# Rescheduled last stretch: second LayerNorm timing, region padding writes, block-table split, and the additions of the last two groups moved to the vector engine

A Trainium2 kernel in raw Bass, reviewed for correctness before it was run.

## The reference

~~~python
import numpy as np
import jax
import jax.numpy as jnp
def _softmax(x, axis=-1):
    return jax.nn.softmax(x, axis=axis)
def _gelu(x):
    return jax.nn.gelu(x, approximate=True)
def _silu(x):
    return jax.nn.silu(x)
def _sigmoid(x):
    return jax.nn.sigmoid(x)
def _layernorm(x, axis=-1, eps=1e-05):
    m = jnp.mean(x, axis=axis, keepdims=True)
    v = jnp.var(x, axis=axis, keepdims=True)
    return (x - m) / jnp.sqrt(v + eps)
def _scatter_add(tgt, idx, src, axis=0):
    return tgt.at[idx].add(src)
def _segment_sum(src, seg, n):
    return jax.ops.segment_sum(src, seg, n)
kernel_name = 'mk_seq_postln_d1_jaxref_r4_feef26'
def setup_inputs(seed: int=0):
    np.random.seed(seed)
    _w = jnp.asarray
    def _L0_attn_setup():
        import jax, jax.numpy as jnp
        import numpy as np
        B, N, C = (8, 1024, 256)
        key = jax.random.key(seed)
        k1, k2, k3 = jax.random.split(key, 3)
        x = jax.random.normal(k1, (B, N, C), dtype=jnp.float32)
        w_qkv = jax.random.normal(k2, (3 * C, C), dtype=jnp.float32) * C ** (-0.5)
        w_conv1 = jax.random.normal(k3, (C,), dtype=jnp.float32) * C ** (-0.5)
        return {'x': x, 'w_qkv': w_qkv, 'w_conv1': w_conv1}
    _L0_attn_in = _L0_attn_setup()
    def _L0_ffn_setup():
        import jax, jax.numpy as jnp
        import numpy as np
        D = 256
        H = 192
        E = 8
        K = 2
        NS = 2
        ROUTE_SCALE = 1.0
        def _gated_mlp(x, w1, w2):
            h = x @ w1.T
            y, g = jnp.split(h, 2, axis=-1)
            return y * jax.nn.silu(g) @ w2.T
        key = jax.random.key(seed)
        ks = jax.random.split(key, 6)
        s = 0.02
        return {'x': jax.random.normal(ks[0], (2, 256, D), jnp.float32), 'gate_w': jax.random.normal(ks[1], (E, D), jnp.float32) * s, 'W1': jax.random.normal(ks[2], (E, 2 * H, D), jnp.float32) * s, 'W2': jax.random.normal(ks[3], (E, D, H), jnp.float32) * s, 'Ws1': jax.random.normal(ks[4], (2 * NS * H, D), jnp.float32) * s, 'Ws2': jax.random.normal(ks[5], (D, NS * H), jnp.float32) * s}
    _L0_ffn_in = _L0_ffn_setup()
    _d = {'L0_attn_x': _L0_attn_in['x'], 'L0_attn_w_qkv': _L0_attn_in['w_qkv'], 'L0_attn_w_conv1': _L0_attn_in['w_conv1'], 'L0_ffn_gate_w': _L0_ffn_in['gate_w'], 'L0_ffn_W1': _L0_ffn_in['W1'], 'L0_ffn_W2': _L0_ffn_in['W2'], 'L0_ffn_Ws1': _L0_ffn_in['Ws1'], 'L0_ffn_Ws2': _L0_ffn_in['Ws2']}
    _x0 = _d['L0_attn_x']
    _d['L0_attn_x'] = jax.random.normal(jax.random.fold_in(jax.random.key(seed), 1), (2, 2048, 256), dtype=_x0.dtype)
    del _x0
    return _d
def reference(L0_attn_x, L0_attn_w_qkv, L0_attn_w_conv1, L0_ffn_gate_w, L0_ffn_W1, L0_ffn_W2, L0_ffn_Ws1, L0_ffn_Ws2):
    def _L0_attn_ref(x, w_qkv, w_conv1):
        import jax, jax.numpy as jnp
        import numpy as np
        B, N, C = (8, 1024, 256)
        b, n, c = x.shape
        scale = c ** (-0.5)
        qkv = jnp.einsum('bnc,dc->bnd', x, w_qkv)
        q = qkv[..., :c]
        k = qkv[..., c:2 * c]
        v = qkv[..., 2 * c:]
        agent = jnp.einsum('bnc,c->bn', q, w_conv1)
        agent_attn = jax.nn.softmax(jnp.einsum('bn,bnc->bc', agent * scale, k), axis=-1)
        agent_v = jax.nn.softmax(jnp.einsum('bc,bnc->bn', agent_attn, v), axis=-1)
        agent_v = jnp.einsum('bn,bnc->bc', agent_v, v)
        agent_tok = jax.nn.softmax(agent[:, :, None], axis=-1)
        return agent_tok * agent_v[:, None, :]
    def _L0_ffn_ref(x, gate_w, W1, W2, Ws1, Ws2):
        import jax, jax.numpy as jnp
        import numpy as np
        D = 256
        H = 192
        E = 8
        K = 2
        NS = 2
        ROUTE_SCALE = 1.0
        def _gated_mlp(x, w1, w2):
            h = x @ w1.T
            y, g = jnp.split(h, 2, axis=-1)
            return y * jax.nn.silu(g) @ w2.T
        x_shape = x.shape
        xf = x.reshape(-1, D)
        T = xf.shape[0]
        scores = jax.nn.softmax((xf @ gate_w.T).astype(jnp.float32), axis=-1)
        top_vals, top_idx = jax.lax.top_k(scores, K)
        weights = (top_vals * ROUTE_SCALE).astype(x.dtype)
        w_dense = jnp.zeros((T, E), x.dtype).at[jnp.arange(T)[:, None], top_idx].set(weights)
        h = jnp.einsum('td,ehd->teh', xf, W1)
        y, g = jnp.split(h, 2, axis=-1)
        eo = jnp.einsum('teh,edh->ted', y * jax.nn.silu(g), W2)
        z = jnp.einsum('te,ted->td', w_dense, eo)
        z = z + _gated_mlp(xf, Ws1, Ws2)
        return z.reshape(x_shape)
    x = L0_attn_x
    x = _layernorm(x + _L0_attn_ref(x, L0_attn_w_qkv, L0_attn_w_conv1), axis=-1)
    x = _layernorm(x + _L0_ffn_ref(x, L0_ffn_gate_w, L0_ffn_W1, L0_ffn_W2, L0_ffn_Ws1, L0_ffn_Ws2), axis=-1)
    return x
_drawn_inputs = setup_inputs
def setup_inputs(seed=0):
    import zlib
    import numpy as np
    out = dict(_drawn_inputs(seed))
    spreads = {}
    factors = {'L0_ffn_gate_w': 8.0,
     'L0_ffn_W1': 8.0,
     'L0_ffn_W2': 8.0,
     'L0_ffn_Ws1': 2.875,
     'L0_ffn_Ws2': 2.794}
    for name, (base, spread) in spreads.items():
        noise = np.random.default_rng([zlib.crc32(name.encode()), seed]).standard_normal(out[name].shape)
        drawn = base * np.exp(spread * noise) if base else spread * noise
        out[name] = jnp.asarray(drawn.astype(out[name].dtype))
    for name, factor in factors.items():
        out[name] = (out[name] * factor).astype(out[name].dtype)
    return out
~~~

## The kernel before

This version passed the check below.

Parts that the change does not touch are left out, as marked.

~~~python
from contextlib import ExitStack
import numpy as np
import concourse.bass as bass
import concourse.mybir as mybir
F32 = mybir.dt.float32
F32R = mybir.dt.float32r
I32 = mybir.dt.int32
BF16 = mybir.dt.bfloat16
ALU = mybir.AluOpType
ACT = mybir.ActivationFunctionType
AX = mybir.AxisListType
RMAX = bass.bass_isa.ReduceOp.max
RADD = bass.bass_isa.ReduceOp.add
P = 128
B, N, C = 2, 2048, 256
TB = N // P
NT = B * TB
KC = C // P
E, K, H = 8, 2, 192
F = 2 * H
HS = 384
MC = HS // P
G = 4
GT = G * P
NG = NT // G
NP = NG // 2
EPS = 1e-5
NEAREST = 1.5 * 2.0 ** 23
SCALE = float(C) ** -0.5
CAP = B * N + P
BLOCKS = (K * B * N + E * (P - 1)) // P
NBK = -(-BLOCKS // 4) * 4
PAIRS = NBK // 2
IDLE = NBK - K * B * N // P
ROWS = E * CAP + IDLE * P
CX = C + 2 + E
DUMMY = K * B * N
OUTS = DUMMY + NBK * P
HR = H - P
RING = 1536
FULL = 16
FULL_AFTER = 3
PHASES = NG - FULL_AFTER + 3
SEGS = PHASES * E
HIDDEN = 3
LAST = NG - 1
CHUNKS = (2, 0, 1)
HALF = NG - 0.5
BY_BLOCK = PAIRS - 4
# ... lines 50 to 60 left out
def post_norm_layer(nc, x, w_qkv, w_kv_t, w_conv, gate_t, w1_t, w2_t, ws1_t, ws2_t, out):
    rows_in = nc.dram_tensor("rows_in", [ROWS, CX], F32, kind="Internal").ap()
    rows_out = nc.dram_tensor("rows_out", [OUTS, C], F32, kind="Internal").ap()
    with ExitStack() as ctx:
        def sb(name, shape, dt=F32):
            return ctx.enter_context(nc.sbuf_tensor(name, shape, dt))
        def sem(name):
            return ctx.enter_context(nc.semaphore(name))
# ... lines 69 to 79 left out
        with nc.sbuf_tensor("bx", [P, 4, GT], F32R) as bx:
# ... lines 81 to 154 left out
        bank = ctx.enter_context(nc.psum_tensor("bank", [P, 8, 512], F32))
# ... lines 156 to 185 left out
        spare_rows = [work[:, n * 4 * CX:n * 4 * CX + 4 * C].rearrange("p (k j c) -> p k j c", k=K, c=C) for n in range(2)]
        def last_results(n, k):
            return x2[k][:, 2 * n:2 * n + 2, 0:C] if n < 2 else spare_rows[n - 2][:, k]
        tokf = tok[:].rearrange("p b t -> p (b t)")
        bank_x, bank_h = banks[0:2], [bank[:, 2 + 2 * n:4 + 2 * n] for n in range(2)]
        bank_t, bank_y = banks[6], banks[7]
        s_x = [sem(f"x_loaded{n}") for n in range(NG)]
        s_wq, s_wk, s_wv, s_wvt, s_gate = (sem(f"{n}_loaded") for n in ("wq", "wk", "wv", "wv_t", "gate"))
        s_raw = [sem(f"raw_loaded{n}") for n in range(10)]
        s_whi, s_wlo, s_ghi, s_glo = sem("weights_hi"), sem("weights_lo"), sem("gate_hi"), sem("gate_lo")
        s_mem, s_zero, s_set = sem("cleared"), sem("padding_cleared"), sem("constants")
        s_pad = sem("padding_written")
        s_a, s_apsum = sem("conv_spread"), sem("agent_row")
        s_dve, s_pe, s_act = ([sem(f"att{b}_{n}") for b in range(B)] for n in ("vector", "tensor", "scalar"))
# ... lines 200 to 210 left out
        s_newton = [sem(f"ln1_newton{n}") for n in range(4)]
        s_h, s_sg, s_pr = sem("hidden_psum"), sem("silu"), sem("product")
        s_hhi, s_ht = sem("hidden_hi"), sem("hidden")
        s_z = [sem(f"shared_psum{u}") for u in range(2)]
        s_zev = [sem(f"shared_added{u}") for u in range(2)]
        s_tb, s_tbl, s_pack = sem("table_steps"), sem("block_table"), sem("experts_packed")
        s_entry, s_table = sem("block_entries"), sem("table_psum")
        s_ends = sem("ends_of_regions")
        s_same, s_row, s_to = sem("second_choices"), sem("block_rows"), sem("block_places")
        s_ld = [sem(f"rows_loaded{n}") for n in range(4)]
# ... lines 221 to 226 left out
        s_soft = [sem(f"row_{n}") for n in ("denominators", "reciprocals", "exps", "sums", "shares", "seconds")]
        s_got = [sem(f"results_added{q}") for q in range(NG - 2)]
        s_last_in = [[sem(f"last_results{n}_{k}") for k in range(K)] for n in range(4)]
        s_last_x = [sem(f"last_added{k}") for k in range(K)]
        s_bst, s_var, s_std = sem("ln2_sums"), sem("ln2_stats"), sem("ln2_std")
        s_vare, s_rough, s_last = sem("ln2_var_eps"), sem("ln2_rough"), sem("last_tiles_ready")
        s_n = [sem(f"ln2_newton{n}") for n in range(3)]
        s_r = sem("ln2_root_steps")
        s_fine, s_centre = sem("ln2_rstd"), sem("last_centred")
        s_keep, s_given = sem("last_rows_kept"), sem("results_given")
        s_p, s_pshift = sem("ln2_pool_steps"), sem("ln2_pool_shift")
        s_shift = sem("ln2_shift")
        s_fin, s_out, s_tick = sem("ln2_ready"), sem("out_stored"), sem("wait_taken")
        block = ctx.enter_context(nc.Block())
        DVE = ["g_row", "g", "max", "rcp", "col", "lmax", "mrow", "neg", "prcp", "s_row", "s"]
        PE = ["g", "g_spread", "logits", "col", "r", "lmax_t", "lmax_b", "psum", "s_spread", "value"]
        SCALAR = ["exp", "p"]
        def dve(name):
            return 1 + DVE.index(name)
# ... lines 246 to 249 left out
        LN_AHEAD = 2
        EARLY = 10
        DOTS = ([("agent", 0, t) for t in range(TB)] + [("agent", 1, t) for t in range(EARLY)]
                + [("logit", 0, t) for t in range(TB)] + [("agent", 1, t) for t in range(EARLY, TB)]
                + [("logit", 1, t) for t in range(TB)])
        def dot_at(kind, b, t):
            return 1 + DOTS.index((kind, b, t))
        token_bank, max_bank, sum_bank = (banks[5], banks[3]), (banks[6], banks[3]), (banks[7], banks[3])
        NEWTONS = [(0, 2 * G), (2 * G, 4 * G), (4 * G, 5 * G), (5 * G, 6 * G), (6 * G, 7 * G), (7 * G, NT)]
        MEASURED = {19: (0, 0), 20: (0, 1), 21: (1, 0), 22: (1, 1), 24: (2, 0), 25: (2, 1), 27: (3, 0), 28: (3, 1),
                    31: (4, 0), 32: (4, 1), 36: (5, 0)}
        SCALED = {24: 0, 30: 1, 35: 2}
        FINISHED = {25: (0, 0), 26: (0, 1), 27: (1, 0), 28: (1, 1), 31: (2, 0), 32: (2, 1), 33: (3, 0), 34: (3, 1),
                    36: (4, 0), 37: (4, 1)}
        STATS = [(q, h) for q in range(NG) for h in range(2)]
        def newton_of(t):
            return [n for n, (first, last) in enumerate(NEWTONS) if first <= t < last][0]
        def stat_at(q, h):
            return 1 + STATS.index((q, h))
        SPANS = [slice(0, FULL), slice(FULL, NBK)]
        def spread(n, k):
            at, size = n * F, SPANS[n].stop - SPANS[n].start
            return banks[3][:, at + k * size:at + (k + 1) * size]
        def hidden(g, m):
            return MC * g + m
        def buf(g, m):
            return hidden(g, m) % 2
# ... lines 277 to 280 left out
        def shared_bank(g, u):
            return (banks[7], banks[1])[u] if g == LAST else banks[4 + 2 * buf(g, 1) + u]
        def chunk(g, n):
            return CHUNKS[n] if g == LAST else n
        def route_bank(g):
            return banks[7] if g == LAST else banks[2]
        def result(j, b):
            if j >= BY_BLOCK and (b or j == PAIRS - 1):
                return banks[j % 2][:, 0:C]
            return bank_y[:, b * C:(b + 1) * C]
        def pairs(step):
            for j in range(PAIRS + 2):
                step(j, lambda d, j=j: j + d if 0 <= j + d < PAIRS else None)
        def parts(s1, s2, a, b, r):
            return ([s1[:].rearrange("p k f -> p (k f)"), s2[:].rearrange("p m c -> p (m c)")]
                    + [a[:, 2 * n:2 * n + 2].rearrange("p e k f -> p (e k f)") for n in range(4)]
                    + [w[:, 4 * n:4 * n + 4].rearrange("p e c -> p (e c)") for w in (b, r) for n in range(2)])
        HI = parts(ws1hi, ws2hi, w1hi, w2hi, w2rhi)
        LO = parts(ws1lo, ws2lo, w1lo, w2lo, w2rlo)
        PIECES = len(HI)
        DMAS = [1, 1, 2, 2, 2, 2, 1, 1, 2, 2]
        RAW = [ring[n % 3][:, 0:HI[n].shape[1]] for n in range(PIECES)]
        @block.sync
        def _(sp):
            def load_x(q):
                b, t = q * G // TB, q * G % TB
                sp.dma_start(xs[:, q * G:(q + 1) * G, :],
                             x[b].rearrange("(p j) c -> p j c", j=TB)[:, t:t + G, :]).then_inc(s_x[q], 16)
            def room_for(n):
# ... lines 310 to 316 left out
            sp.dma_start(wv, w_qkv[2 * C:3 * C].rearrange("(k p) c -> p k c", p=P)).then_inc(s_wv, 16)
            for q in range(NP, NG):
                load_x(q)
            sp.dma_start(RAW[0].rearrange("p (k f) -> p k f", k=KC),
                         ws1_t.rearrange("(k p) f -> p k f", p=P)).then_inc(s_raw[0], 16)
            sp.dma_start(gatef[:], gate_t.rearrange("(k p) e -> p k e", p=P)).then_inc(s_gate, 16)
            sp.dma_start(RAW[1].rearrange("p (m c) -> p m c", m=MC),
                         ws2_t.rearrange("(m p) c -> p m c", p=P)).then_inc(s_raw[1], 16)
            sp.dma_start(wvt, w_kv_t[:, C:2 * C].rearrange("(k p) c -> p k c", p=P)).then_inc(s_wvt, 16)
# ... lines 326 to 340 left out
            for n in range(IDLE):
                sp.dma_start(rows_in[E * CAP + n * P:E * CAP + (n + 1) * P, :], clear[:]).then_inc(s_pad, 16)
            def load_rows(j):
                if j >= 4:
                    sp.wait_ge(s_bxp, j - 3)
                    sp.wait_ge(s_to, (j - 4) // 2 + 1)
                for b in range(2 * j, 2 * j + width(j)):
                    r = sp.value_load(brow[0:1, b:b + 1], min_val=0, max_val=ROWS - P)
                    sp.dma_start(xq[j // 2 % 2][:, b % 4], rows_in[bass.ds(r, P), :]).then_inc(s_ld[j % 4], 16)
            sp.wait_ge(s_wlo, PIECES)
            for n in range(2):
                sp.wait_ge(s_sc[n], 16 * K * G * ((FULL_AFTER + 1 - n) // 2))
            sp.wait_ge(s_tbl, 1)
            for j in range(4):
                load_rows(j)
            for j in range(4, FULL // 2 - 1):
                load_rows(j)
            sp.wait_ge(s_ends, 1)
            for e in range(E):
                r = sp.value_load(zrow[0:1, e:e + 1], min_val=0, max_val=ROWS - P)
                sp.dma_start(rows_in[bass.ds(r, P), :], clear[:]).then_inc(s_pad, 16)
            load_rows(FULL // 2 - 1)
            for n in range(2):
                sp.wait_ge(s_sc[n], 16 * K * G * NP)
            sp.wait_ge(s_pad, 16 * (IDLE + E))
            sp.wait_ge(s_tbl, 2)
            for j in range(FULL // 2, PAIRS):
                load_rows(j)
            results = rows_out[0:DUMMY].rearrange("(k b p j) c -> k b p j c", k=K, b=B, p=P)
            def load_last(n, closed):
                at = TB - 2 * G + 2 * n
                for m in range(4):
                    sp.wait_ge(s_st[m], stored(m, closed))
                for k in range(K):
                    sp.dma_start(last_results(n, k), results[k, B - 1][:, at:at + 2]).then_inc(s_last_in[n][k], 16)
            def store(t, tiles):
                b, j = t // TB, t % TB
                sp.dma_start(out[b].rearrange("(p j) c -> p j c", j=TB)[:, j:j + tiles, :],
                             xs[:, t:t + tiles, :]).then_inc(s_out, 16)
            def store_groups(groups):
                for q in groups:
                    sp.wait_ge(s_fin, 2 * q + 2)
                    store(q * G, G)
            store_groups(range(3))
            for u in range(2):
                sp.wait_ge(s_zev[u], LAST)
            sp.wait_ge(s_keep, 1)
            for n in range(2):
                load_last(n, closed_pairs(NG - 1))
            store_groups([3])
            load_last(2, closed_pairs(HALF))
            store_groups([4])
            load_last(3, PAIRS)
            store_groups([5, 6])
            sp.wait_ge(s_fin, 2 * NG - 1)
            sp.wait_ge(s_last, 1)
            store(NT - G, 2)
            sp.wait_ge(s_last, 2)
            store(NT - 2, 2)
            sp.wait_ge(s_out, 16 * (NG + 1))
        @block.gpsimd
        def _(pool):
# ... lines 403 to 409 left out
            pool.memset(tri, 1.0)
            pool.memset(clear[:, 0:C], 0.0)
            pool.memset(clear[:, C:CX], float(OUTS)).then_inc(s_mem, 1)
            pool.wait_ge(s_mem, 2)
            pool.affine_select(out=ident[:], in_=ident[:], compare_op=ALU.not_equal, fill=1.0, base=0,
# ... lines 415 to 434 left out
            def low(n):
                pool.wait_ge(s_whi, n + 1)
                size = HI[n].shape[1]
                width = size if n < 6 else 2 * P
                for at in (slice(c, c + width) for c in range(0, size, width)):
                    ins = pool.tensor_tensor(LO[n][:, at], RAW[n][:, at], HI[n][:, at].bitcast(F32), ALU.subtract)
# ... lines 441 to 468 left out
            pool.wait_ge(s_rs, 4)
            for q in range(NG):
                pool.wait_ge(s_slot, q + 1)
                for t in range(G):
                    if t == 2 and 0 < q < NG - 2:
                        rough_rstd(q + 2)
                    for k in range(K):
                        pool.indirect_dma_start(
                            rows_in[0:E * CAP, :], bass.IndirectOffsetOnAxis(slot[:, q * G + t, k:k + 1], 0),
                            x2[q % 2][:, t, :], None).then_inc(s_sc[q % 2], 16)
                if q == 0:
                    rough_rstd(2)
                elif q < 5:
                    low(5 + q)
            results = rows_out[0:DUMMY].rearrange("(k b p j) c -> k b p j c", k=K, b=B, p=P)
            def add_results(q, k):
                if k:
                    pool.wait_ge(s_got[q], 16)
                pool.dma_start(xs[:, q * G:(q + 1) * G, :], results[k, q * G // TB][:, q * G % TB:q * G % TB + G],
                               accum_op=ALU.add).then_inc(s_got[q], 16)
            def rough_rstd2(n):
                first, last = NEWTONS[n]
                tiles = slice(first, last)
                pool.wait_ge(s_var, stat_at(last // G - 1, 1))
                pool.tensor_scalar(ln2[0][:, tiles], mv[:, tiles, 1], EPS, None, ALU.add).then_inc(s_vare, 1)
                pool.wait_ge(s_vare, n + 1)
                pool.tensor_tensor(ln2[1][:, tiles], ln2[0][:, tiles], half[:, 0:last - first], ALU.pow).then_inc(s_rough, 1)
            ADDS = {12: (0, 0), 13: (1, 0), 14: (0, 1), 16: (1, 1), 17: (2, 0), 19: (2, 1), 20: (3, 0), 22: (3, 1), 24: (4, 0),
                    26: (4, 1), 28: (5, 0), 30: (5, 1)}
            ROUGH = {21: 0, 27: 1, 32: 2}
            def scale_and_shift(n):
                tiles, done = slice(*NEWTONS[n]), 5 * (n - HIDDEN)
                mean, var = mv[:, tiles, 0], ln2[0][:, tiles]
                rough, work, fine, shift = (a[:, tiles] for a in ln2[1:])
                pool.wait_ge(s_rough, n + 1)
                pool.tensor_tensor(work, rough, rough, ALU.mult).then_inc(s_p, 1)
                pool.wait_ge(s_p, done + 1)
                pool.tensor_tensor(work, work, var, ALU.mult).then_inc(s_p, 1)
                pool.wait_ge(s_p, done + 2)
# ... lines 508 to 514 left out
            for j in range(PAIRS):
                if j % 2 == 0:
                    pool.wait_ge(s_to, j // 2 + 1)
                if j in ROUGH:
                    rough_rstd2(ROUGH[j])
                if j < BY_BLOCK:
                    pool.wait_ge(s_byev, results_signalled(j + 1))
                for b in range(width(j)):
                    if j >= BY_BLOCK:
                        pool.wait_ge(s_byev, results_signalled(j) + b + 1)
                    pool.indirect_dma_start(
                        rows_out[:, :], bass.IndirectOffsetOnAxis(place[:, 2 * j + b:2 * j + b + 1], 0),
                        by[j % 4][:, b * C:(b + 1) * C], None).then_inc(s_st[j % 4], 16)
                if j in ADDS:
                    q, k = ADDS[j]
                    if k == 0:
                        for n in range(4):
                            pool.wait_ge(s_st[n], stored(n, closed_pairs(max(q + 1, FULL_AFTER - 1))))
                        for u in range(2):
                            pool.wait_ge(s_zev[u], q + 1)
                    add_results(q, k)
            tiles = slice((NG - 2) * G + 2, (NG - 1) * G)
            for k in range(K):
                pool.wait_ge(s_last_in[1][k], 16)
                if k:
                    pool.wait_ge(s_given, k)
                pool.tensor_tensor(xs[:, tiles, :], xs[:, tiles, :], last_results(1, k), ALU.add).then_inc(s_given, 1)
            for n in (HIDDEN, HIDDEN + 1):
                rough_rstd2(n)
                scale_and_shift(n)
        @block.scalar
        def _(act):
            def high(n):
                act.wait_ge(s_raw[n], 16 * DMAS[n])
                act.activation(HI[n], RAW[n], ACT.Copy).then_inc(s_whi, 1)
            def token_exp(b):
                act.wait_ge(s_tsh, b + 1)
                act.activation(tok[:, b, :], tok2[:, b, :], ACT.Exp).then_inc(s_tex, 1)
            def channel_exp(b):
                act.wait_ge(s_dve[b], dve("max"))
                if b:
                    act.wait_ge(s_pe[0], pe_at("col"))
                act.activation(att[:], banks[4][:, 0:C], ACT.Exp, bias=small[:, b, 0:1],
                               accum_out=small[:, b, 1:2]).then_inc(s_act[b], 1)
            def value_exp(b):
                act.wait_ge(s_dve[b], dve("neg"))
                act.activation(agent[:, b, :], lv[:, b, :], ACT.Exp, bias=small[:, b, 5:6],
                               accum_out=small[:, b, 6:7]).then_inc(s_act[b], 1)
            def statistics(g, parts=1):
                size = G // parts
                for part in range(parts):
                    tiles = slice(g * G + part * size, g * G + (part + 1) * size)
                    act.wait_ge(s_add, tiles.stop)
                    act.activation(nmean[:, tiles], rowsum[:, tiles], ACT.Copy, scale=-1.0 / C).then_inc(s_nm, 1)
                    act.wait_ge(s_nm, part + 1 if g == 0 else g + 2)
                    for t in range(tiles.start, tiles.stop):
                        if t >= 2:
                            act.wait_ge(s_sq, t - 1)
                        act.activation(squares[:, t % 2], xs[:, t, :], ACT.Square, bias=nmean[:, t:t + 1],
                                       accum_out=square[:, t:t + 1]).then_inc(s_sq, 1)
            token_exp(0)
# ... lines 576 to 584 left out
            high(4)
            statistics(0, 2)
            channel_exp(1)
            high(5)
            def normalise(g):
                act.wait_ge(s_rs, 2 * g + 2)
                if g >= 2:
                    act.wait_ge(s_sc[g % 2], 16 * K * G * (g // 2))
                    act.wait_ge(s_zev[1], g - 1)
                for t in range(G):
                    tile = g * G + t
# ... lines 596 to 598 left out
            def rows_hi(g):
                for k in range(KC):
                    act.wait_ge(s_xtp, KC * g + k + 1)
                    act.activation(xthi[:, k, :], banks[k][:], ACT.Copy).then_inc(s_xhi, 1)
            def silu(g, m):
                act.wait_ge(s_h, hidden(g, m) + 1)
                act.activation(sg[buf(g, m)], hidden_banks(g, m)[1][:], ACT.Silu).then_inc(s_sg, 1)
            def hidden_hi(g, m):
                act.wait_ge(s_pr, hidden(g, m) + 1)
                act.activation(hthi[:, chunk(g, m), :], prod[buf(g, m)], ACT.Copy).then_inc(s_hhi, 1)
# ... lines 609 to 644 left out
            act.wait_ge(s_x2, LAST)
            act.activation(xs[:, LAST * G:NT, :], x2[LAST % 2][:, :, 0:C], ACT.Copy).then_inc(s_keep, 1)
            def finish_tiles(tiles):
                n = newton_of(tiles[0])
                if n < HIDDEN:
                    act.wait_ge(s_shift, n + 1)
                else:
                    act.wait_ge(s_pshift, n + 1 - HIDDEN)
                for t in tiles:
                    ins = act.activation(xs[:, t, :], xs[:, t, :], ACT.Identity, bias=ln2[4][:, t:t + 1],
                                         scale=ln2[3][:, t:t + 1])
                ins.then_inc(s_fin, 1)
            def halves(q, h):
                return range(q * G + 2 * h, q * G + 2 * h + 2)
            def step(i, at):
# ... lines 660 to 685 left out
                    if j < BY_BLOCK:
                        ins.then_inc(s_byev, 1)
                if i in FINISHED:
                    finish_tiles(halves(*FINISHED[i]))
            pairs(step)
            def deviations(n):
                first, last = NEWTONS[n]
                act.wait_ge(s_var, max(stat_at(t // G, t % G // 2) for t in range(first, last)))
                act.activation(ln2[0][:, first:last], mv[:, first:last, 1], ACT.Sqrt, bias=epst[:], scale=0.25).then_inc(s_std, 1)
            def finish(q):
                for h in range(2):
                    finish_tiles(halves(q, h))
            for m in range(MC):
                silu(LAST, m)
                hidden_hi(LAST, m)
            act.preload_act_table(ACT.Sqrt)
            finish(5)
            finish(6)
            deviations(5)
            act.activation(ln2[4][:, NT - G:NT - G + 1], mv[:, NT - G, 0:1], ACT.Copy, scale=-1.0).then_inc(s_centre, 1)
            act.wait_ge(s_centre, 1)
            act.activation(xs[:, NT - G, :], xs[:, NT - G, :], ACT.Identity,
                           bias=ln2[4][:, NT - G:NT - G + 1]).then_inc(s_centre, 1)
            act.wait_ge(s_centre, 2)
            act.wait_ge(s_fine, HIDDEN + 1)
            act.activation(xs[:, NT - G, :], xs[:, NT - G, :], ACT.Copy, scale=ln2[3][:, NT - G:NT - G + 1]).then_inc(s_fin, 1)
        @block.tensor
        def _(pe):
# ... lines 714 to 719 left out
            def weighted_sum(bank, b, tiles, kind=None):
                for t in tiles:
                    if kind:
                        pe.wait_ge(s_dot, dot_at(kind, b, t))
                    q = slice(t % 4 * 32, t % 4 * 32 + 32)
                    mm = pe.matmul(bank[q, 0:C], padded[:, b, t, :], xs[:, b * TB + t, :], start=(t < 4),
                                   stop=(t >= TB - 4))
                return mm
# ... lines 728 to 809 left out
            def logits_of(g):
# ... lines 811 to 813 left out
                if g == LAST:
                    pe.wait_ge(s_zev[1], g)
                for t in range(G):
                    steps = [(xt, k) for xt in (xthi, xtlo) for k in range(KC)]
# ... lines 818 to 822 left out
            def first_layer(g, m, parts=(0, 1)):
# ... lines 824 to 827 left out
                for h in parts:
                    o, bank = h * HS + chunk(g, m) * P, hidden_banks(g, m)[h]
                    if m == 0 and 0 < g < LAST:
                        pe.wait_ge(s_zev[h], g)
                    steps = [(w, xt, k) for w, xt in ((ws1hi, xthi), (ws1hi, xtlo), (ws1lo, xthi)) for k in range(KC)]
                    for a, (w, xt, k) in enumerate(steps):
# ... lines 834 to 910 left out
            for g in range(LAST):
                group(g)
            pe.wait_ge(s_xt, NG)
            block_transposes(0)
            block_transposes(1)
# ... lines 916 to 919 left out
            def step(i, at):
                if (j := at(1)) is not None and j > 1:
                    block_transposes(j)
                if (j := at(0)) is not None:
# ... lines 924 to 929 left out
                    if j == 1:
                        for u in range(2):
                            pe.wait_ge(s_zev[u], LAST)
                    pe.wait_ge(s_bx, j + 1)
                    steps = [(bx, w, k) for bx, w in ((bxhi, w1hi), (bxlo, w1hi), (bxhi, w1lo)) for k in range(KC)]
# ... lines 935 to 953 left out
                if (j := at(-2)) is not None:
                    pe.wait_ge(s_bht, j + 1)
                    if j == 0:
                        pe.wait_ge(s_slot, NG)
                    if 1 <= j <= BY_BLOCK:
                        pe.wait_ge(s_byev, results_signalled(j))
# ... lines 960 to 988 left out
        def _(vec):
# ... lines 990 to 1014 left out
            def channel_max(b):
                vec.wait_ge(s_pe[b], pe_at("logits"))
                vec.tensor_reduce(small[:, b, 0:1], banks[4][:, 0:C], AX.X, ALU.max, negate=True).then_inc(s_dve[b], 1)
            def channel_sum(b):
                vec.wait_ge(s_act[b], act_at("exp"))
# ... lines 1020 to 1024 left out
            def lane_max(b):
                vec.wait_ge(s_dot, dot_at("logit", b, TB - 1))
                vec.tensor_reduce(small[:, b, 2:3], lv[:, b, :], AX.X, ALU.max).then_inc(s_dve[b], 1)
            def token_max(b):
                vec.wait_ge(s_pe[b], pe_at("lmax_t"))
# ... lines 1030 to 1190 left out
            def full_rows():
                vec.tensor_tensor(base[:, 0:E], eblock[:], first_of[:, 0:E], ALU.subtract)
                table(vec.tensor_tensor(count, eblock[:], full[:, 0], ALU.add))
                table(vec.tensor_tensor(base[:, E:2 * E], count, first_of[:, E:2 * E], ALU.subtract))
                table(vec.tensor_tensor(jump[:, 0:2 * E - 1], base[:, 1:2 * E], base[:, 0:2 * E - 1], ALU.subtract))
                entries(2 * E - 1, last[:, 0:2 * E - 1], base[:, 0:1])
                table(vec.tensor_scalar(full.rearrange("p h e -> p (h e)"), last, float(FULL), None, ALU.min))
                table(vec.scalar_tensor_tensor(first_of, first_of, float(FULL), full.rearrange("p h e -> p (h e)"), ALU.min,
                                               ALU.subtract))
                table(vec.tensor_tensor(taken[:], starts[:, 0], starts[:, 1], ALU.add))
                table(vec.scalar_tensor_tensor(ends[:, 0], taken[:], -1.0, ends[:, 0], ALU.mult, ALU.max))
            def rest_rows():
                blocks_of(ends[:, PHASES - 2], middle[:], above)
                blocks_of(ends[:, PHASES - 1], begin[:], above)
                vec.tensor_tensor(lens[:, 0], ends[:, 0], taken[:], ALU.add)
                table(vec.tensor_tensor(lens[:, 1:PHASES], ends[:, 1:PHASES], ends[:, 0:PHASES - 1], ALU.subtract))
                table(vec.tensor_tensor_scan(upto[:], unit[:], lens[:].rearrange("p h e -> p (h e)"), float(FULL), ALU.mult,
                                             ALU.add))
                vec.tensor_scalar(base[:, SEGS:SEGS + 1], upto[:, SEGS - 1:SEGS], -1.0, float(E * CAP // P), ALU.mult, ALU.add)
                table(vec.tensor_tensor(lens[:], ends[:], upto[:].rearrange("p (h e) -> p h e", e=E), ALU.subtract))
                table(vec.tensor_tensor(base[:, 0:SEGS].rearrange("p (h e) -> p h e", e=E), lens[:],
                                        eblock[:].unsqueeze(1).broadcast_to([P, PHASES, E]), ALU.add))
                table(vec.tensor_tensor(jump[:], base[:, 1:SEGS + 1], base[:, 0:SEGS], ALU.subtract))
                entries(SEGS, upto[:], base[:, 0:1])
# ... lines 1215 to 1218 left out
            def hidden_lo(g, m):
                vec.wait_ge(s_hhi, hidden(g, m) + 1)
                c = chunk(g, m)
                vec.tensor_tensor(htlo[:, c, :], prod[buf(g, m)], hthi[:, c, :].bitcast(F32),
                                  ALU.subtract).then_inc(s_ht, 1)
            def add_routed_input(g, u):
                tiles = slice(g * G + 2 * u, g * G + 2 * u + 2)
                rows = xs[:, tiles, :] if g == LAST else x2[g % 2][:, 2 * u:2 * u + 2, 0:C]
                if g == LAST:
                    vec.wait_ge(s_keep, 1)
                vec.wait_ge(s_z[u], g + 1)
                vec.tensor_tensor(xs[:, tiles, :], shared_bank(g, u)[:].rearrange("p (t c) -> p t c", t=2), rows,
                                  ALU.add).then_inc(s_zev[u], 1)
            def block_lo(j):
                vec.wait_ge(s_bxhi, j + 1)
                at = slice(0, C * width(j))
                vec.tensor_tensor(bxlo[j % 2][:, at], bank_x[j % 2][:, at], bxhi[j % 2][:, at].bitcast(F32),
                                  ALU.subtract).then_inc(s_bx, 1)
            def tables(g):
                if g + 1 == FULL_AFTER:
                    vec.wait_ge(s_slot, g)
                    vec.wait_ge(s_set, 2)
                    blocks_of(ends[:, 0], begin[:], above)
                elif g == FULL_AFTER:
                    full_blocks()
                elif g > FULL_AFTER:
                    vec.wait_ge(s_slot, g)
                    blocks_of(ends[:, g + 1 - FULL_AFTER], begin[:], above)
# ... lines 1247 to 1310 left out
            slots(LAST)
            vec.wait_ge(s_slot, NG)
            vec.tensor_copy(zrow[:], begin[0:1, :]).then_inc(s_ends, 1)
            def destinations(q):
                quad = slice(4 * q, 4 * q + 4)
# ... lines 1316 to 1343 left out
            def step(i, at):
# ... lines 1345 to 1349 left out
                if (j := at(0)) is not None:
                    vec.wait_ge(s_bsg, j + 1)
                    used = slice(0, width(j))
                    vec.tensor_tensor(bprod[j % 2][:, used, 0:H], bank_h[j % 2][:, used, 0:H], bsg[j % 2][:, used],
                                      ALU.mult).then_inc(s_bpr, 1)
# ... lines 1355 to 1358 left out
                if (j := at(-1)) is not None:
                    split = bank_t.rearrange("p (b k t) -> p b k t", b=2, k=2)
                    vec.wait_ge(s_bhhi, j + 1)
                    used = slice(0, width(j))
                    vec.tensor_tensor(bhlo[j % 2][:, used], split[:, used, 0], bhhi[j % 2][:, used, 0].bitcast(F32),
                                      ALU.subtract)
                    vec.tensor_tensor(bhhi[j % 2][HR:P, used, 1], split[0:HR, used, 1],
                                      bhhi[j % 2][0:HR, used, 1].bitcast(F32), ALU.subtract).then_inc(s_bht, 1)
                if i == PAIRS - 1:
                    weights(i // 2)
                if i == 1:
                    rest_rows()
                if i == 5:
                    pack_experts(slice(FULL // 4, NBK // 4))
                if i in MEASURED:
                    statistics(*MEASURED[i])
                if i in SCALED:
                    scale_and_shift(SCALED[i])
            def statistics(q, h):
                n = 2 * (q - (NG - 2)) + h
                if n < 0:
                    vec.wait_ge(s_got[q], 16 * K)
                elif n == 1:
                    vec.wait_ge(s_given, K)
                else:
                    tiles = slice(q * G + 2 * h, q * G + 2 * h + 2)
                    if q == LAST:
                        vec.wait_ge(s_zev[h], NG)
                    for k in range(K):
                        vec.wait_ge(s_last_in[n][k], 16)
                        vec.tensor_tensor(xs[:, tiles, :], xs[:, tiles, :], last_results(n, k),
                                          ALU.add).then_inc(s_last_x[k], 1)
                        vec.wait_ge(s_last_x[k], max(n, 1))
                at = 2 * (stat_at(q, h) % 2)
                for t in range(2):
                    ins = vec.bn_stats(bst[:, at + t, :], xs[:, q * G + 2 * h + t, :])
                ins.then_inc(s_bst, 1)
                vec.wait_ge(s_bst, stat_at(q, h))
                for t in range(2):
                    ins = vec.bn_aggr(mv[:, q * G + 2 * h + t, :], bst[:, at + t, :])
                ins.then_inc(s_var, 1)
            def scale_and_shift(n):
                tiles = slice(*NEWTONS[n])
                mean, var = mv[:, tiles, 0], mv[:, tiles, 1]
                std, rough, work, fine, shift = (a[:, tiles] for a in ln2)
                if n < HIDDEN:
# ... lines 1405 to 1411 left out
                    vec.tensor_tensor(fine, rough, work, ALU.mult).then_inc(s_fine, 1)
                else:
                    vec.wait_ge(s_std, 1)
                    vec.reciprocal(rough, std).then_inc(s_r, 1)
# ... lines 1416 to 1421 left out
                if n < HIDDEN:
                    vec.wait_ge(s_fine, n + 1)
                    vec.scalar_tensor_tensor(shift, mean, -1.0, fine, ALU.mult, ALU.mult).then_inc(s_shift, 1)
            def finish(tiles):
                vec.wait_ge(s_fine, HIDDEN + 1)
                for t in tiles:
                    ins = vec.tensor_scalar(xs[:, t, :], xs[:, t, :], mv[:, t, 0:1], ln2[3][:, t:t + 1], ALU.subtract, ALU.mult)
                ins.then_inc(s_last, 1)
            pairs(step)
            statistics(5, 1)
            product(LAST, 0)
            statistics(6, 0)
            hidden_lo(LAST, 0)
            product(LAST, 1)
            hidden_lo(LAST, 1)
            product(LAST, 2)
            statistics(6, 1)
            hidden_lo(LAST, 2)
            for u in range(2):
                add_routed_input(LAST, u)
            statistics(7, 0)
            statistics(7, 1)
            scale_and_shift(len(NEWTONS) - 1)
            finish([NT - 3])
            finish([NT - 2, NT - 1])
def kernel(**inputs):
    import concourse.bacc as bacc
    from concourse.bass_utils import run_bass_kernel_spmd
    def laid(a, *axes):
        return np.ascontiguousarray(np.transpose(inputs[a], axes) if axes else inputs[a])
    nc = bacc.Bacc("TRN2", target_bir_lowering=False, num_devices=1)
    arrays = {
# ... lines 1454 to 1463 left out
    args = [nc.dram_tensor(n, a.shape, mybir.dt.from_np(a.dtype), kind="ExternalInput").ap() for n, a in arrays.items()]
    out = nc.dram_tensor("out", (B, N, C), F32, kind="ExternalOutput").ap()
# ... lines 1466 to 1469 left out
~~~

## The change

The change shortens the end of the kernel. Group 4 is measured, scaled and finished earlier. The padding writes are spread between row loads, and the table for the remaining blocks is split over two steps. The vector engine takes over every addition of expert results for the last two token groups through a new `give(n)`, so the Pool engine goes straight to the normalisation roots. The shared-expert work of the last group, its result additions and its statistics are interleaved so that each half starts as soon as its inputs arrive.

~~~diff
--- before.py
+++ after.py
@@ -232,9 +232,9 @@
         s_vare, s_rough, s_last = sem("ln2_var_eps"), sem("ln2_rough"), sem("last_tiles_ready")
         s_n = [sem(f"ln2_newton{n}") for n in range(3)]
         s_r = sem("ln2_root_steps")
         s_fine, s_centre = sem("ln2_rstd"), sem("last_centred")
-        s_keep, s_given = sem("last_rows_kept"), sem("results_given")
+        s_keep = sem("last_rows_kept")
         s_p, s_pshift = sem("ln2_pool_steps"), sem("ln2_pool_shift")
         s_shift = sem("ln2_shift")
         s_fin, s_out, s_tick = sem("ln2_ready"), sem("out_stored"), sem("wait_taken")
         block = ctx.enter_context(nc.Block())
@@ -256,12 +256,12 @@
             return 1 + DOTS.index((kind, b, t))
         token_bank, max_bank, sum_bank = (banks[5], banks[3]), (banks[6], banks[3]), (banks[7], banks[3])
         NEWTONS = [(0, 2 * G), (2 * G, 4 * G), (4 * G, 5 * G), (5 * G, 6 * G), (6 * G, 7 * G), (7 * G, NT)]
         MEASURED = {19: (0, 0), 20: (0, 1), 21: (1, 0), 22: (1, 1), 24: (2, 0), 25: (2, 1), 27: (3, 0), 28: (3, 1),
-                    31: (4, 0), 32: (4, 1), 36: (5, 0)}
-        SCALED = {24: 0, 30: 1, 35: 2}
+                    30: (4, 0), 31: (4, 1), 36: (5, 0)}
+        SCALED = {24: 0, 30: 1, 33: 2}
         FINISHED = {25: (0, 0), 26: (0, 1), 27: (1, 0), 28: (1, 1), 31: (2, 0), 32: (2, 1), 33: (3, 0), 34: (3, 1),
-                    36: (4, 0), 37: (4, 1)}
+                    35: (4, 0), 36: (4, 1)}
         STATS = [(q, h) for q in range(NG) for h in range(2)]
         def newton_of(t):
             return [n for n, (first, last) in enumerate(NEWTONS) if first <= t < last][0]
         def stat_at(q, h):
@@ -352,15 +352,16 @@
                 sp.wait_ge(s_sc[n], 16 * K * G * ((FULL_AFTER + 1 - n) // 2))
             sp.wait_ge(s_tbl, 1)
             for j in range(4):
                 load_rows(j)
-            for j in range(4, FULL // 2 - 1):
+            pads = {4: range(0, 1), 5: range(1, 4), 6: range(4, 6), 7: range(6, E)}
+            for j in range(4, FULL // 2):
                 load_rows(j)
-            sp.wait_ge(s_ends, 1)
-            for e in range(E):
-                r = sp.value_load(zrow[0:1, e:e + 1], min_val=0, max_val=ROWS - P)
-                sp.dma_start(rows_in[bass.ds(r, P), :], clear[:]).then_inc(s_pad, 16)
-            load_rows(FULL // 2 - 1)
+                if j == 4:
+                    sp.wait_ge(s_ends, 1)
+                for e in pads[j]:
+                    r = sp.value_load(zrow[0:1, e:e + 1], min_val=0, max_val=ROWS - P)
+                    sp.dma_start(rows_in[bass.ds(r, P), :], clear[:]).then_inc(s_pad, 16)
             for n in range(2):
                 sp.wait_ge(s_sc[n], 16 * K * G * NP)
             sp.wait_ge(s_pad, 16 * (IDLE + E))
             sp.wait_ge(s_tbl, 2)
@@ -380,17 +381,16 @@
             def store_groups(groups):
                 for q in groups:
                     sp.wait_ge(s_fin, 2 * q + 2)
                     store(q * G, G)
-            store_groups(range(3))
+            store_groups(range(4))
             for u in range(2):
                 sp.wait_ge(s_zev[u], LAST)
             sp.wait_ge(s_keep, 1)
             for n in range(2):
                 load_last(n, closed_pairs(NG - 1))
-            store_groups([3])
+            store_groups([4])
             load_last(2, closed_pairs(HALF))
-            store_groups([4])
             load_last(3, PAIRS)
             store_groups([5, 6])
             sp.wait_ge(s_fin, 2 * NG - 1)
             sp.wait_ge(s_last, 1)
@@ -493,10 +493,10 @@
                 pool.tensor_scalar(ln2[0][:, tiles], mv[:, tiles, 1], EPS, None, ALU.add).then_inc(s_vare, 1)
                 pool.wait_ge(s_vare, n + 1)
                 pool.tensor_tensor(ln2[1][:, tiles], ln2[0][:, tiles], half[:, 0:last - first], ALU.pow).then_inc(s_rough, 1)
             ADDS = {12: (0, 0), 13: (1, 0), 14: (0, 1), 16: (1, 1), 17: (2, 0), 19: (2, 1), 20: (3, 0), 22: (3, 1), 24: (4, 0),
-                    26: (4, 1), 28: (5, 0), 30: (5, 1)}
-            ROUGH = {21: 0, 27: 1, 32: 2}
+                    26: (4, 1), 29: (5, 0), 31: (5, 1)}
+            ROUGH = {21: 0, 27: 1, 30: 2}
             def scale_and_shift(n):
                 tiles, done = slice(*NEWTONS[n]), 5 * (n - HIDDEN)
                 mean, var = mv[:, tiles, 0], ln2[0][:, tiles]
                 rough, work, fine, shift = (a[:, tiles] for a in ln2[1:])
@@ -532,14 +532,8 @@
                             pool.wait_ge(s_st[n], stored(n, closed_pairs(max(q + 1, FULL_AFTER - 1))))
                         for u in range(2):
                             pool.wait_ge(s_zev[u], q + 1)
                     add_results(q, k)
-            tiles = slice((NG - 2) * G + 2, (NG - 1) * G)
-            for k in range(K):
-                pool.wait_ge(s_last_in[1][k], 16)
-                if k:
-                    pool.wait_ge(s_given, k)
-                pool.tensor_tensor(xs[:, tiles, :], xs[:, tiles, :], last_results(1, k), ALU.add).then_inc(s_given, 1)
             for n in (HIDDEN, HIDDEN + 1):
                 rough_rstd2(n)
                 scale_and_shift(n)
         @block.scalar
@@ -691,17 +685,19 @@
             def deviations(n):
                 first, last = NEWTONS[n]
                 act.wait_ge(s_var, max(stat_at(t // G, t % G // 2) for t in range(first, last)))
                 act.activation(ln2[0][:, first:last], mv[:, first:last, 1], ACT.Sqrt, bias=epst[:], scale=0.25).then_inc(s_std, 1)
-            def finish(q):
-                for h in range(2):
-                    finish_tiles(halves(q, h))
-            for m in range(MC):
-                silu(LAST, m)
-                hidden_hi(LAST, m)
+            silu(LAST, 0)
+            hidden_hi(LAST, 0)
+            silu(LAST, 1)
+            hidden_hi(LAST, 1)
+            silu(LAST, 2)
+            finish_tiles(halves(5, 0))
+            hidden_hi(LAST, 2)
+            finish_tiles(halves(5, 1))
             act.preload_act_table(ACT.Sqrt)
-            finish(5)
-            finish(6)
+            finish_tiles(halves(6, 0))
+            finish_tiles(halves(6, 1))
             deviations(5)
             act.activation(ln2[4][:, NT - G:NT - G + 1], mv[:, NT - G, 0:1], ACT.Copy, scale=-1.0).then_inc(s_centre, 1)
             act.wait_ge(s_centre, 1)
             act.activation(xs[:, NT - G, :], xs[:, NT - G, :], ACT.Identity,
@@ -1198,11 +1194,12 @@
                 table(vec.scalar_tensor_tensor(first_of, first_of, float(FULL), full.rearrange("p h e -> p (h e)"), ALU.min,
                                                ALU.subtract))
                 table(vec.tensor_tensor(taken[:], starts[:, 0], starts[:, 1], ALU.add))
                 table(vec.scalar_tensor_tensor(ends[:, 0], taken[:], -1.0, ends[:, 0], ALU.mult, ALU.max))
-            def rest_rows():
+            def rest_ends():
                 blocks_of(ends[:, PHASES - 2], middle[:], above)
                 blocks_of(ends[:, PHASES - 1], begin[:], above)
+            def rest_rows():
                 vec.tensor_tensor(lens[:, 0], ends[:, 0], taken[:], ALU.add)
                 table(vec.tensor_tensor(lens[:, 1:PHASES], ends[:, 1:PHASES], ends[:, 0:PHASES - 1], ALU.subtract))
                 table(vec.tensor_tensor_scan(upto[:], unit[:], lens[:].rearrange("p h e -> p (h e)"), float(FULL), ALU.mult,
                                              ALU.add))
@@ -1366,30 +1363,29 @@
                                       bhhi[j % 2][0:HR, used, 1].bitcast(F32), ALU.subtract).then_inc(s_bht, 1)
                 if i == PAIRS - 1:
                     weights(i // 2)
                 if i == 1:
+                    rest_ends()
+                if i == 2:
                     rest_rows()
                 if i == 5:
                     pack_experts(slice(FULL // 4, NBK // 4))
                 if i in MEASURED:
                     statistics(*MEASURED[i])
                 if i in SCALED:
                     scale_and_shift(SCALED[i])
+            def give(n):
+                tiles = slice((NG - 2) * G + 2 * n, (NG - 2) * G + 2 * n + 2)
+                for k in range(K):
+                    vec.wait_ge(s_last_in[n][k], 16)
+                    vec.tensor_tensor(xs[:, tiles, :], xs[:, tiles, :], last_results(n, k),
+                                      ALU.add).then_inc(s_last_x[k], 1)
+                    vec.wait_ge(s_last_x[k], n + 1)
             def statistics(q, h):
-                n = 2 * (q - (NG - 2)) + h
-                if n < 0:
+                if q < NG - 2:
                     vec.wait_ge(s_got[q], 16 * K)
-                elif n == 1:
-                    vec.wait_ge(s_given, K)
-                else:
-                    tiles = slice(q * G + 2 * h, q * G + 2 * h + 2)
-                    if q == LAST:
-                        vec.wait_ge(s_zev[h], NG)
-                    for k in range(K):
-                        vec.wait_ge(s_last_in[n][k], 16)
-                        vec.tensor_tensor(xs[:, tiles, :], xs[:, tiles, :], last_results(n, k),
-                                          ALU.add).then_inc(s_last_x[k], 1)
-                        vec.wait_ge(s_last_x[k], max(n, 1))
+                elif q == LAST:
+                    vec.wait_ge(s_zev[h], NG)
                 at = 2 * (stat_at(q, h) % 2)
                 for t in range(2):
                     ins = vec.bn_stats(bst[:, at + t, :], xs[:, q * G + 2 * h + t, :])
                 ins.then_inc(s_bst, 1)
@@ -1428,20 +1424,24 @@
                     ins = vec.tensor_scalar(xs[:, t, :], xs[:, t, :], mv[:, t, 0:1], ln2[3][:, t:t + 1], ALU.subtract, ALU.mult)
                 ins.then_inc(s_last, 1)
             pairs(step)
             statistics(5, 1)
+            give(0)
+            statistics(6, 0)
             product(LAST, 0)
-            statistics(6, 0)
+            give(1)
             hidden_lo(LAST, 0)
             product(LAST, 1)
+            statistics(6, 1)
             hidden_lo(LAST, 1)
             product(LAST, 2)
-            statistics(6, 1)
             hidden_lo(LAST, 2)
-            for u in range(2):
-                add_routed_input(LAST, u)
-            statistics(7, 0)
-            statistics(7, 1)
+            give(2)
+            add_routed_input(LAST, 0)
+            statistics(LAST, 0)
+            add_routed_input(LAST, 1)
+            give(3)
+            statistics(LAST, 1)
             scale_and_shift(len(NEWTONS) - 1)
             finish([NT - 3])
             finish([NT - 2, NT - 1])
 def kernel(**inputs):
~~~

## The check

The check is the build for the chip, then a run in the instruction-level simulator with its race detector on. The run must end, and the outputs must be finite and agree with the reference within bounds. The ways it can end:

A. it passes
B. a data race: two accesses to the same memory (SBUF, PSUM or DRAM) that nothing orders, a PSUM bank conflict among them
C. a semaphore race: a wait that different increments can meet, or an increment or clear that is not ordered with a wait and can change what the wait sees
D. deadlock or hang: instructions wait on each other for ever, whether the build finds the cycle, the simulator stops, or the run times out
E. NaN or inf turns up in an output or on the way
F. wrong values: finite, but they differ from the reference by more than the check allows
G. a read of memory that was never written or still holds another tile's data, or an access out of bounds
H. the build refuses the kernel: no space, an operand or instruction that the hardware rules do not allow, or a check of the builder such as low-precision accumulation
I. the chip stops the program with an error

## The review, before the run

Constants: NG = 8, LAST = 7, PAIRS = 36, BY_BLOCK = 32, and `pairs(step)` runs i = 0..37.

**Group 4 moved earlier.**
- Vector at i = 30 waits `s_got[4]` ≥ 32. Pool issues those adds at j = 24 and 26.
- Pool's rough root 2 at j = 30 waits `s_var` ≥ 10, which vector reaches at i = 31. Nothing up to vector i = 31 needs the scatter of pair 30, because `by[2]` is next refilled for pair 34.
- `SCALED` at 33 follows that root, and `FINISHED` at 35 and 36 follows the shift. No cycle.
- `ADDS` for group 5 move later (29, 31), still before vector's wait at i = 36.

**Padding.**
- The ranges 0..1, 1..4, 4..6 and 6..8 give eight writes, so the wait for `16 * (IDLE + E)` still matches.
- `s_ends` is raised before vector enters `pairs`, so waiting for it after `load_rows(4)` closes no cycle.
- The early loads read only full blocks, and the pads start at region ends.

**Stores and last loads.** Every `load_last` follows the same or a later `s_fin` count than before: 8, 8, 10, 10. The x2 buffers are still guarded by `s_zev` ≥ 7 and `s_keep`.

**Scalar tail.**
- `hidden_hi(LAST, 1)` still precedes `silu(LAST, 2)`, so the two `sg` and `prod` buffers keep their order.
- `s_fin` reaches 10 + 4 + 1 = 15 = `2 * NG - 1`.
- `finish_tiles(halves(5, 0))` needs `s_pshift` ≥ 1. That rests on `statistics(5, 1)`, which vector runs before it needs anything from this tail.

**Table split.** `rest_rows` now ends at i = 2. Its PE partner is not shown, so a hang stays possible if PE awaits the entries before finishing its own step 2.

**Statistics.** The order is still (5,1), (6,0), (6,1), (7,0), (7,1). It agrees with `stat_at` and the alternating `bst` slots.

**The four gives.**
- `s_last_x[k]` counts 1 to 4, and `vec.wait_ge(s_last_x[k], n + 1)` matches.
- give(0) and give(1) read xs tiles written by `add_routed_input(6, u)`. SP waited `s_zev[u]` ≥ 7 before issuing the loads whose `s_last_in` these gives await, so they are ordered.
- give(2) reads tiles 28–29, copied by the scalar engine. SP waited `s_keep` before those loads. The routed add that follows comes after `s_last_x[1]` ≥ 3. Ordered.

give(3) is the reverse case. The sequence is `add_routed_input(LAST, 1)`, then `give(3)`, then `statistics(LAST, 1)`.
- The first writes xs tiles 30–31 and raises `s_zev[1]` to 8.
- give(3) then reads and rewrites the same tiles after only `vec.wait_ge(s_last_in[3][0], 16)`.
- That DMA depends on SP's `s_zev` ≥ 7 and on the stored pairs. It does not depend on `s_zev[1]` = 8.
- The wait `vec.wait_ge(s_zev[h], NG)` now stands in `statistics`, after both adds. The old code waited there before its result additions.

So a read-after-write and a write-after-write on xs[:, 30:32] have no semaphore between them.

Both instructions run on the vector engine, but queue order does not cover this. The Trainium skill's "VectorE: DVE Perf Modes" says the drain between vector instructions does not make a same-engine read-after-write safe. The kernel itself follows that rule: `s_last_x` is awaited after each add, `s_bst` between stats and aggregation, and `s_sq` even before a scratch slot is rewritten. A race detector should report this pair.

**Numerics.** Adding expert results before the shared term in tiles 28–29 changes only rounding.

Least trust: `add_routed_input(LAST, 1)` followed directly by `give(3)`.

A 9%, B 77%, C 2%, D 8%, E 1%, F 1%, G 1%, H 1%, I 0%.

Forecast: B

## The result

The version failed with a data race.

~~~text
RaceCondition: Single-core race (core 0)
READ(xs) without proper synchronization with prior op WRITE(xs) which is DVE instruction #951, but this READ is only synchronized with DVE instructions through #948.
Prior Instruction I-9318 : DVE TensorTensor wait:S[shared_psum1]>=8 out=[dt.float32@xs_set+7680:[[8192, 128], [1, 512]]] in=[dt.float32@bank_set+512:[[4096, 128], [1, 512]], dt.float32@xs_set+7680:[[8192, 128], [1, 512]]] op=AluOpType.add  update:S[shared_added1]++1
Current Instruction I-9320 : DVE TensorTensor wait:S[last_results3_0]>=16 out=[dt.float32@xs_set+7680:[[8192, 128], [1, 512]]] in=[dt.float32@xs_set+7680:[[8192, 128], [1, 512]], dt.float32@stage_set+1064:[[6144, 128], [1, 512]]] op=AluOpType.add  update:S[last_added0]++1
~~~

## The repair

A later version passed the same check. Against the failing version:

~~~diff
--- before.py
+++ after.py
@@ -1433,18 +1433,19 @@
             product(LAST, 1)
             statistics(6, 1)
             hidden_lo(LAST, 1)
             product(LAST, 2)
             hidden_lo(LAST, 2)
             give(2)
             add_routed_input(LAST, 0)
             statistics(LAST, 0)
             add_routed_input(LAST, 1)
+            vec.wait_ge(s_zev[1], NG)
             give(3)
             statistics(LAST, 1)
             scale_and_shift(len(NEWTONS) - 1)
             finish([NT - 3])
             finish([NT - 2, NT - 1])
 def kernel(**inputs):
     import concourse.bacc as bacc
     from concourse.bass_utils import run_bass_kernel_spmd
     def laid(a, *axes):
~~~

## Why

**The fault.** In the tail of the vector program the change puts `add_routed_input(LAST, 1)` directly before `give(3)`. Both write the same part of `xs`.

`add_routed_input(LAST, 1)` covers tiles 7·4 + 2 = 30 to 31. With 256 columns per tile this starts at element 30·256 = 7680 and runs for 512. It ends in `.then_inc(s_zev[u], 1)`.

`give(3)` computes `(NG - 2) * G + 2 * n` = 24 + 6 = 30, the same tiles. Its first add reads `xs[:, tiles, :]` after a single wait, `vec.wait_ge(s_last_in[n][k], 16)`.

That wait concerns the DMA which brought the expert results. SP issued the DMA after waiting `s_zev[u]` ≥ 7, `s_keep` ≥ 1 and `s_fin` ≥ 10, plus the stored pairs. None of these implies the eighth increment of `s_zev[1]`. So the add that raises it and the add that reads its result are ordered only by standing in one queue.

**The message.**
- The prior instruction writes `xs_set+7680`, reads `bank_set+512` (which is `banks[1]`) and raises `shared_added1`. It is `add_routed_input(LAST, 1)`.
- The current instruction reads `xs_set+7680` and `stage_set+1064`. The offset is 4·CX = 4·266, the first half of `spare_rows[1]`, which is `last_results(3, 0)`. It waits only on `last_results3_0`. It is the first add of `give(3)`.
- The numbers fit the code before it. The last own-engine wait is `vec.wait_ge(s_bst, stat_at(q, h))` in `statistics(LAST, 0)`, which covers the second `bn_stats`: #948. Two `bn_aggr` follow as #949 and #950, and the routed add is #951.

**How the change opened it.** The old `statistics` waited `vec.wait_ge(s_zev[h], NG)` before its result additions, so the same pair was ordered. The change moved the additions into `give` and left the wait in `statistics`, which for this half runs after `give(3)`.

The first half is safe because its order is reversed. `give(2)` ends in `vec.wait_ge(s_last_x[k], n + 1)`, then the routed add runs, and `statistics(LAST, 0)` waits `s_zev[0]` before reading.

**The repair.** It adds one line, `vec.wait_ge(s_zev[1], NG)`, between the two calls. `s_zev[1]` is raised once per group, eight times in all, so only `add_routed_input(LAST, 1)` can bring it to NG = 8. The wait therefore holds `give(3)` until that write is complete, and orders both its read and its rewrite. This is a cure, not a silencing of the check. The same wait inside `statistics(LAST, 1)` is now redundant.

The repaired version passed with only this line added. The moved group 4 steps, the spread padding, the split table, the new store order and the scalar tail therefore needed no repair for the check. Calling `give(3)` before `add_routed_input(LAST, 1)`, as in the first half, would probably also order the pair (not run).

The evidence does not show whether the simulated outputs of the failing version were wrong, since the run stopped at the race.

## On a chip

The skill page on VectorE says that the drain between two vector instructions does not make a same-engine read-after-write safe, and it reports stale reads measured on trn2, so the missing wait is a real hazard. The cases measured there are a per-partition scalar and the tail of a tile just written; a second pass over the whole tile in the same order, as here, is not among them. Whether a chip would return stale sums for this pair is therefore not settled.

## The review in hindsight

The review named the cause and the right letter. The deciding step was to ask of each `give(n)` which semaphore stands between it and the routed add on the same tiles. For `give(3)` it listed what the awaited DMA depends on and found that "It does not depend on `s_zev[1]` = 8." It then saw that the `s_zev` wait "now stands in `statistics`, after both adds", where the old code had it before the result additions.

It also refused to count queue order on one engine as synchronisation, and backed this with the kernel's own waits on `s_last_x` and `s_bst`. It treated the two halves separately, which matters because the first half runs in the opposite order and is safe.

The 8% it left for a hang rested on the split table, whose partner is not printed. The repaired version kept that split and passed.

## What to carry to other kernels

When a body is split out of a function, list the waits that stood before it and ask for each new call site which of them still comes first. A wait left behind in the old function may now run after the access it protected. A vector instruction that reads or rewrites bytes an earlier vector instruction wrote should have a wait on that write's completion before it, and a wait on a DMA's semaphore supplies it only if that DMA was itself issued behind the earlier write's completion, directly or through other waits. Where two halves run in different orders, check each half by itself.
